# A change to a kernel

A Trainium2 kernel in Tile for eight cores. Each change is traced through the code before it is run; then its result is given, and at the end why.

## The inputs

From the reference program:

~~~python
kernel_name = 'mk_macaron_d1_jaxref_r8_86c20f'
~~~

The reference program's inputs, by name, type and shape, before any split over the cores:

~~~text
L0_attn_x: bfloat16 [4, 512, 512]
L0_attn_Wqkv: bfloat16 [512, 384]
L0_attn_bqkv: bfloat16 [384]
L0_attn_Wo: bfloat16 [128, 512]
L0_attn_bo: bfloat16 [512]
L0_ffn_router_w: bfloat16 [512, 16]
L0_ffn_router_b: bfloat16 [16]
L0_ffn_router_bias: bfloat16 [16]
L0_ffn_ew1: bfloat16 [16, 512, 128]
L0_ffn_eb1: bfloat16 [16, 128]
L0_ffn_ew2: bfloat16 [16, 512, 128]
L0_ffn_eb2: bfloat16 [16, 128]
L0_ffn_ew3: bfloat16 [16, 128, 512]
L0_ffn_eb3: bfloat16 [16, 512]
L0_ffn_sw1: bfloat16 [512, 256]
L0_ffn_sb1: bfloat16 [256]
L0_ffn_sw2: bfloat16 [512, 256]
L0_ffn_sb2: bfloat16 [256]
L0_ffn_sw3: bfloat16 [256, 512]
L0_ffn_sb3: bfloat16 [512]
~~~

## The kernel

This version passes the check below.

~~~python
import concourse.bass as bass
from concourse import mybir
from concourse.libnrt import ArmIdentity, get_dma_mask_from_physical, logical_to_physical_core_id
import ml_dtypes
import numpy as np
BF = mybir.dt.bfloat16
F32 = mybir.dt.float32
U32 = mybir.dt.uint32
ALU = mybir.AluOpType
ACT = mybir.ActivationFunctionType
AX = mybir.AxisListType
ET = mybir.EngineType
CORE = (ET.PE, ET.Activation, ET.DVE)
E = 16
D = 512
NBASE = 3
NEAR = 8
LEVELS = ((3,), (4,), (5,), (6,), (7,), (8, 9), (10, 11), (12, 13, 14, 15))
def input_shard_spec():
    return {"L0_attn_x": (("core_a", "core_b"), "hbm", None)}
def kernel(tc, ins, outs):
    nc = tc.nc
    out = outs[0]
    g = {k[3:]: v for k, v in ins.items()}
    with (
        tc.sbuf_pool(name="const", bufs=1) as cp,
        tc.sbuf_pool(name="work", bufs=2) as wp,
        tc.sbuf_pool(name="big", bufs=1) as bp,
        tc.psum_pool(name="ps", bufs=2) as pp,
        tc.manual_schedule(engines=set(CORE)),
    ):
        x0 = [bp.tile([128, D], BF, name=f"x0_{j}") for j in range(2)]
        xv = g["attn_x"][0, :, :].rearrange("(p j) d -> j p d", j=2)
        nc.sync.dma_start(out=x0[0][:], in_=xv[0])
        nc.scalar.dma_start(out=x0[1][:], in_=xv[1])
        rb = cp.tile([128, E], BF, name="rb")
        nc.scalar.dma_start(out=rb[:], in_=g["ffn_router_b"][:].partition_broadcast(128))
        rbias = cp.tile([128, E], BF, name="rbias")
        nc.scalar.dma_start(out=rbias[:], in_=g["ffn_router_bias"][:].partition_broadcast(128))
        cst = np.zeros((128, 273), dtype=np.float32)
        cst[:, :128] = np.eye(128)
        cst[:, 128:144] = np.arange(16)
        cst[:, 144] = np.arange(128)
        cst[:, 145:273] = 2 * np.eye(128)
        ident = cp.tile([128, 273], BF, name="ident")
        nc.scalar.dma_start(out=ident[:], in_=nc.inline_tensor(cst.astype(ml_dtypes.bfloat16), name="cst")[:, :])
        nc.scalar.preload_act_table_set("exp_and_others")
        rw = cp.tile([128, 4, E], BF, name="rw")
        nc.sync.dma_start(out=rw[:], in_=g["ffn_router_w"][:, :].rearrange("(p k) e -> p k e", k=4))
        sw1 = cp.tile([128, 4, 256], BF, name="sw1")
        sw2 = cp.tile([128, 4, 256], BF, name="sw2")
        sw3 = cp.tile([128, 2, D], BF, name="sw3")
        sb = cp.tile([128, 2, 2], BF, name="sb")
        eb12 = cp.tile([16, 2, 128], BF, name="eb12")
        nc.sync.dma_start(out=eb12[:, 0, :], in_=g["ffn_eb1"][:, :])
        nc.sync.dma_start(out=eb12[:, 1, :], in_=g["ffn_eb2"][:, :])
        nc.sync.dma_start(out=sw1[:], in_=g["ffn_sw1"][:, :].rearrange("(p k) i -> p k i", k=4))
        nc.sync.dma_start(out=sw2[:], in_=g["ffn_sw2"][:, :].rearrange("(p k) i -> p k i", k=4))
        mhalf = cp.tile([128, 2], F32, name="mhalf")
        nc.gpsimd.memset(mhalf[:], -0.5)
        b3 = cp.tile([17, D], BF, name="b3")
        rows = cp.tile([1, 384], BF, name="rows")
        wqkv = cp.tile([128, 4, 384], BF, name="wqkv")
        wo = cp.tile([128, D], BF, name="wo")
        bo = cp.tile([128, D], BF, name="bo")
        nc.gpsimd.dma_start(out=sb[:, 0, :], in_=g["ffn_sb1"][:].rearrange("(p k) -> p k", k=2))
        nc.gpsimd.dma_start(out=sb[:, 1, :], in_=g["ffn_sb2"][:].rearrange("(p k) -> p k", k=2))
        ones = cp.tile([128, 512], BF, name="ones")
        nc.vector.memset(ones[:], 1.0)
        gT = cp.tile([17, 256], BF, name="gT")
        nc.vector.memset(gT[:], 1.0)
        w1 = [cp.tile([128, 4, 128], BF, name=f"w1_{s}") for s in range(E)]
        w2 = [cp.tile([128, 4, 128], BF, name=f"w2_{s}") for s in range(E)]
        w3 = [cp.tile([128, D], BF, name=f"w3_{s}") for s in range(E)]
        w3l = [bp.tile([128, D], BF, name=f"w3l{i}") for i in range(2)]
        hT = {k: bp.tile([128, 256], BF, name="h%s%d" % k) for k in [("s", 0), ("s", 1)] + [("e", i) for i in range(NBASE)]}
        for i in range(NBASE, E):
            hT["e", i] = hT["e", NBASE - 1]
        iota = ident[:, 128:144]
        scale = 128 ** -0.5
        def warm(n):
            wt = pp.tile([128, 512], F32, name="wt", tag="hp", bufs=4)
            for _ in range(n):
                nc.tensor.matmul(wt[:], ones[:, 0:128], ones[:], start=True, stop=True)
        def stats(x, mv):
            st = wp.tile([128, 6], F32, name="st", tag="st")
            nc.vector.bn_stats(st[:], x[:])
            return lambda: nc.vector.bn_aggr(mv, st[:])
        def layernorm_T(xt, eps, stats_fill=None, fill=None, n_warm=0):
            mv = wp.tile([128, 2, 2], F32, name="mv", tag="mv")
            xT = wp.tile([128, 4, 256], BF, name="xT", tag="xT")
            aggr = [stats(xt[j], mv[:, j, :]) for j in range(2)]
            for a in aggr:
                a()
            rstd = wp.tile([128, 2], F32, name="rstd", tag="rstd")
            nmr = wp.tile([128, 1], F32, name="nmr", tag="nmr")
            ve = wp.tile([128, 2], F32, name="ve", tag="ve")
            nc.vector.tensor_scalar(ve[:], mv[:, :, 1], eps, None, ALU.add)
            pw = nc.gpsimd.tensor_tensor(rstd[:], ve[:], mhalf[:], ALU.pow)
            more = stats_fill(pw) if stats_fill else None
            nc.vector.scalar_tensor_tensor(nmr[:], mv[:, 0, 0:1], -1.0, rstd[:, 0:1], ALU.mult, ALU.mult)
            xn = [wp.tile([128, D], BF, name=f"xn{j}", tag=f"xn{j}") for j in range(2)]
            tp = [pp.tile([128, 4, 128], BF, name="tp", tag="misc", bufs=2) for j in range(2)]
            nc.vector.tensor_scalar(xn[1][:], xt[1][:], mv[:, 1, 0:1], rstd[:, 1:2], ALU.subtract, ALU.mult)
            nc.scalar.activation(xn[0][:], xt[0][:], ACT.Identity, bias=nmr[:], scale=rstd[:, 0:1])
            if more:
                more()
            if fill:
                fill()
            warm(n_warm)
            for j in (1, 0):
                xk = xn[j][:].rearrange("t (p k) -> t k p", k=4)
                for k in range(4):
                    nc.tensor.transpose(tp[j][:, k, :], xk[:, k, :], ident[:, 0:128])
            nc.vector.tensor_copy(xT[:, :, 128:256], tp[1][:])
            nc.scalar.copy(xT[:, :, 0:128], tp[0][:])
            return xT
        order = cp.tile([128, E], U32, name="order")
        sbf = cp.tile([128, 4], F32, name="sbf")
        def sort(pw):
            sl = cp.tile([128, E], F32, name="sl")
            key = cp.tile([128, E], F32, name="key")
            left = cp.tile([128, E], F32, name="left")
            bm = cp.tile([128, 1], F32, name="bm")
            nc.vector.tensor_reduce(bm[:], rb[:], AX.X, ALU.max)
            nc.vector.tensor_scalar(bm[:], bm[:], -0.5, 5.0, ALU.mult, ALU.add)
            nc.scalar.activation(key[:], rb[:], ACT.Tanh, bias=bm[:], scale=0.5)
            nc.vector.scalar_tensor_tensor(key[:], key[:], 0.5, rbias[:], ALU.mult, ALU.add)
            nc.vector.max(sl[:, 0:8], key[:])
            nc.vector.max_index(order[:, 0:8], sl[:, 0:8], key[:])
            def fetch(s0):
                reg = nc.values_load_multi_w_load_instructions(order[0:1, s0:s0 + 8], engines=[ET.SP], min_val=0, max_val=E - 1,
                                                               skip_runtime_bounds_check_because="indices into a row of 16")[1]
                for i in range(8):
                    e, s = reg[i], s0 + i
                    nc.sync.dma_start(out=w1[s][:], in_=g["ffn_ew1"][bass.ds(e, 1), :, :].rearrange("e (p k) i -> p (e k) i", k=4))
                    nc.sync.dma_start(out=w2[s][:], in_=g["ffn_ew2"][bass.ds(e, 1), :, :].rearrange("e (p k) i -> p (e k) i", k=4))
                    nc.sync.dma_start(out=w3[s][:], in_=g["ffn_ew3"][bass.ds(e, 1), :, :].rearrange("e p d -> p (e d)"))
                    if s == 0:
                        nc.sync.dma_start(out=sw3[:], in_=g["ffn_sw3"][:, :].rearrange("(p k) i -> p k i", k=2))
            fetch(0)
            with tc.issue_after(pw.ins):
                nc.gpsimd.dma_start(out=b3[0:16, :], in_=g["ffn_eb3"][:, :])
                nc.gpsimd.dma_start(out=b3[16:17, :], in_=g["ffn_sb3"][:].unsqueeze(0))
                nc.gpsimd.dma_start(out=wqkv[:], in_=g["attn_Wqkv"][:, :].rearrange("(p k) i -> p k i", k=4))
                nc.gpsimd.dma_start(out=rows[:], in_=g["attn_bqkv"][:].unsqueeze(0))
                nc.gpsimd.dma_start(out=wo[:], in_=g["attn_Wo"][:, :])
                nc.gpsimd.dma_start(out=bo[:], in_=g["attn_bo"][:].partition_broadcast(128))
                nc.gpsimd.tensor_scalar(sbf[:, 0:2], sb[:, 0, :], 0.5, None, ALU.mult)
                nc.gpsimd.tensor_copy(sbf[:, 2:4], sb[:, 1, :])
            def rest():
                nc.vector.match_replace(left[:], sl[:, 0:8], key[:], -3.0e38)
                nc.vector.max(sl[:, 8:16], left[:])
                nc.vector.max_index(order[:, 8:16], sl[:, 8:16], left[:])
                fetch(8)
            return rest
        oh = cp.tile([16, 16], BF, name="oh")
        ohh = cp.tile([16, 16], BF, name="ohh")
        beyond = cp.tile([16, 16], BF, name="beyond")
        b12 = cp.tile([128, 2, 16], F32, name="b12")
        b1h = cp.tile([128, 16], F32, name="b1h")
        def slot_tables():
            nc.vector.tensor_tensor(oh[:], order[0:16, :], ident[0:16, 144:145].to_broadcast([16, 16]), ALU.is_equal)
            rank = cp.tile([16, 17], F32, name="rank")
            nc.vector.tensor_tensor(rank[:, 0:16], oh[:], iota[0:16, :], ALU.mult)
            nc.vector.tensor_scalar(ohh[:], oh[:], 0.5, None, ALU.mult)
            nc.vector.tensor_reduce(rank[:, 16:17], rank[:, 0:16], AX.X, ALU.add)
            nc.vector.tensor_scalar(beyond[:], iota[0:16, :], rank[:, 16:17], None, ALU.is_le)
        def bias_tables():
            nc.scalar.copy(b12[:], bps[:])
            nc.scalar.mul(b1h[:], bps[:, 0, :], 0.5)
        def ffn(xT, phases, finish=None, resid=None, resid2=None, fill=None):
            yp = [pp.tile([128, D], F32, name=f"yp{j}", tag=f"yp{j}", bufs=1) for j in range(2)]
            width = 128 * len(phases[0])
            hs = {}
            def cols(ph):
                return slice(ph * width, (ph + 1) * width)
            def first_layer(ph, kind, i):
                hp = pp.tile([128, 2, width], F32, name="hp", tag="hp", bufs=4)
                for m in range(2):
                    for k in range(4):
                        if kind == "s":
                            w = (sw1, sw2)[m][:, k, :].rearrange("p (q s) -> p s q", s=2)[:, i, :]
                        else:
                            w = (w1, w2)[m][i][:, k, :]
                        nc.tensor.matmul(hp[:, m, :], w, xT[:, k, cols(ph)], start=(k == 0), stop=(k == 3))
                hs[kind, i] = (hT[kind, i], sw3[:, i, :] if kind == "s" else w3[i][:])
                return hp
            def tanh(hp, bh):
                th = wp.tile([128, width], F32, name="th", tag="th", bufs=4)
                nc.scalar.activation(th[:], hp[:, 0, :], ACT.Tanh, bias=bh, scale=0.5)
                return th
            def gate_rows(ph, i):
                gb = pp.tile([128, width], F32, name="gb", tag="misc", bufs=2)
                nc.tensor.matmul(gb[:], ohh[:, i:i + 1].to_broadcast([16, 128]), gT[0:16, cols(ph)], start=True, stop=True)
                gs = wp.tile([128, width], F32, name="gs", tag="gs")
                nc.scalar.copy(gs[:], gb[:])
                return gs
            def combine(ph, i, hp, th, gb, meanwhile=None):
                t1 = wp.tile([128, width], F32, name="t1", tag="t1")
                t2 = wp.tile([128, width], F32, name="t2", tag="t2")
                nc.vector.scalar_tensor_tensor(t1[:], hp[:, 0, :], b12[:, 0, i:i + 1], gb, ALU.add, ALU.mult)
                nc.vector.scalar_tensor_tensor(t2[:], hp[:, 1, :], b12[:, 1, i:i + 1], t1[:], ALU.add, ALU.mult)
                if meanwhile:
                    meanwhile()
                nc.vector.scalar_tensor_tensor(hT["e", i][:, cols(ph)], th[:], 1.0, t2[:], ALU.add, ALU.mult)
            def project(kind, i, j):
                h, w = hs[kind, i]
                nc.tensor.matmul(yp[j][:], h[:, j * 128:(j + 1) * 128], w, start=False, stop=False)
            def b3_gate(j):
                nc.tensor.matmul(yp[j][:], gT[:, j * 128:(j + 1) * 128], b3[:], start=not resid, stop=False)
            lp = [pp.tile([128, E], F32, name="lp", tag="misc", bufs=2) for j in range(2)]
            sc = wp.tile([128, 2, E], F32, name="sc", tag="sc")
            i8 = wp.tile([128, 2, 8], U32, name="i8", tag="i8")
            nmx, ex, sm, rs, m8 = ([wp.tile([128, w], F32, name=f"{n}{j}", tag=f"{n}{j}") for j in range(2)]
                                   for n, w in (("nmx", 1), ("ex", E), ("sm", 1), ("rs", 1), ("m8", 8)))
            for j in range(2):
                for k in range(4):
                    nc.tensor.matmul(lp[j][:], xT[:, k, j * 128:(j + 1) * 128], rw[:, k, :], start=(k == 0), stop=False)
                nc.tensor.matmul(lp[j][:], ones[0:1, 0:128], rb[0:1, :], start=False, stop=True)
            for j in range(2):
                nc.vector.tensor_reduce(nmx[j][:], lp[j][:], AX.X, ALU.max, negate=True)
            for j in range(2):
                nc.scalar.activation(ex[j][:], lp[j][:], ACT.Exp, bias=nmx[j][:], accum_out=sm[j][:])
            early = [first_layer(0, "s", 0), first_layer(0, "s", 1)]
            for j in range(2):
                nc.vector.reciprocal(rs[j][:], sm[j][:])
            for j in range(2):
                nc.vector.scalar_tensor_tensor(sc[:, j, :], ex[j][:], rs[j][:], rbias[:], ALU.mult, ALU.add)
            for j in range(2):
                nc.vector.max(m8[j][:], sc[:, j, :])
            for j in range(2):
                nc.vector.max_index(i8[:, j, :], m8[j][:], sc[:, j, :])
            eq = wp.tile([128, 2, 2, E], BF, name="eq", tag="eq")
            for j in range(2):
                nc.vector.tensor_tensor(eq[:, j, :, :], i8[:, j, 0:2].unsqueeze(2).to_broadcast([128, 2, E]),
                                        iota.unsqueeze(1).to_broadcast([128, 2, E]), ALU.is_equal)
            mk = wp.tile([128, 2, E], BF, name="mk", tag="mk")
            nc.vector.tensor_tensor(mk[:], eq[:, :, 0, :], eq[:, :, 1, :], ALU.add)
            gate = wp.tile([128, 2, E], BF, name="gate", tag="gate")
            nc.vector.tensor_tensor(gate[:], mk[:], sc[:], ALU.mult)
            if fill:
                fill()
            if resid:
                for j in range(2):
                    nc.tensor.matmul(yp[j][:], ident[:, 145:273], resid[j][:], start=True, stop=False)
            early.append(first_layer(0, "e", 0))
            if len(phases) == 2:
                early.append(first_layer(0, "e", 1))
            gp = pp.tile([16, 256], BF, name="gp", tag="misc", bufs=2)
            for j in range(2):
                nc.tensor.transpose(gp[:, j * 128:(j + 1) * 128], gate[:, j, :], ident[:, 0:128])
            ce = pp.tile([16, 2], F32, name="ce", tag="misc", bufs=2)
            for ph, js in enumerate(phases):
                for j in js:
                    nc.tensor.matmul(ce[:, ph:ph + 1], mk[:, j, :], ones[:, 0:1], start=(j == js[0]), stop=(j == js[-1]))
            cb = wp.tile([16, 2], BF, name="cb", tag="cb")
            ctl = wp.tile([1, 2, 8], U32, name="ctl", tag="ctl")
            n_ph = len(phases)
            two = n_ph == 2
            def shared_early(i):
                th = tanh(early[i], sbf[:, i:i + 1])
                hb = wp.tile([128, width], F32, name="hb", tag="hb")
                nc.scalar.activation(hb[:], early[i][:, 0, :], ACT.Identity, bias=sbf[:, i:i + 1], scale=0.5)
                return th, hb
            if two:
                for ph in range(2):
                    nc.scalar.copy(w3l[ph][:], w3[2][:])
            for ph, js in enumerate(phases):
                u = [shared_early(0), shared_early(1)]
                if ph == 0:
                    nc.scalar.copy(gT[0:16, :], gp[:])
                    th0 = tanh(early[2], b1h[:, 0:1])
                if resid2 and ph == 0:
                    nc.scalar.copy(resid2[0][0][:], resid2[1][0][:])
                for i in range(2):
                    t = wp.tile([128, width], F32, name="t2", tag="t2")
                    nc.vector.scalar_tensor_tensor(t[:], early[i][:, 1, :], sbf[:, 2 + i:3 + i], u[i][1][:], ALU.add, ALU.mult)
                    nc.vector.scalar_tensor_tensor(hT["s", i][:, cols(ph)], u[i][0][:], 1.0, t[:], ALU.add, ALU.mult)
                    if i == 0 and ph == 0:
                        nc.vector.tensor_copy(cb[:, 0:n_ph], ce[:, 0:n_ph])
                if two:
                    if ph == 1:
                        early += [first_layer(ph, "e", 0), first_layer(ph, "e", 1)]
                    gbt = pp.tile([128, 3, width], F32, name="gbt", tag="misc", bufs=2)
                    for i in range(3):
                        nc.tensor.matmul(gbt[:, i, :], ohh[:, i:i + 1].to_broadcast([16, 128]), gT[0:16, cols(ph)], start=True, stop=True)
                    gst = wp.tile([128, 3, width], F32, name="gst", tag="gst")
                    nc.scalar.copy(gst[:], gbt[:])
                    gbs = [gst[:, i, :] for i in range(3)]
                else:
                    early.append(first_layer(ph, "e", 1))
                    gbs = [gate_rows(ph, 0)[:]]
                if ph == 0:
                    cs = pp.tile([1, 2, 16], F32, name="cs", tag="misc", bufs=2)
                    for i in range(n_ph):
                        nc.tensor.matmul(cs[:, i, :], cb[:, i:i + 1], beyond[:], start=True, stop=True)
                    nc.vector.tensor_copy(ctl[:, 0:n_ph, 0:5], cs[:, 0:n_ph, 3:8])
                    nc.vector.tensor_copy(ctl[:, 0:n_ph, 5:8], cs[:, 0:n_ph, 8:14].rearrange("p h (a b) -> p h a b", b=2)[:, :, :, 0])
                if ph == 1:
                    th0 = tanh(early[2], b1h[:, 0:1])
                th1 = tanh(early[3], b1h[:, 1:2])
                hp2 = first_layer(ph, "e", 2)
                if not two:
                    gbs.append(gate_rows(ph, 1)[:])
                combine(ph, 0, early[2], th0, gbs[0])
                th2 = tanh(hp2, b1h[:, 2:3])
                if resid2 and ph == 0:
                    nc.scalar.copy(resid2[0][1][:], resid2[1][1][:])
                for j in js:
                    b3_gate(j)
                    project("s", 0, j)
                    project("s", 1, j)
                if not two:
                    gbs.append(gate_rows(ph, 2)[:])
                combine(ph, 1, early[3], th1, gbs[1])
                for j in js:
                    project("e", 0, j)
                combine(ph, 2, hp2, th2, gbs[2])
                if not two:
                    nc.scalar.copy(w3l[ph][:], w3[2][:])
                for j in js:
                    project("e", 1, j)
                cond = nc.values_load_multi_w_load_instructions(ctl[0:1, ph, :], engines=CORE, min_val=0, max_val=1024,
                                                                skip_runtime_bounds_check_because="token counts")[1]
                def late(i):
                    with tc.If(cond[i] > 0):
                        for s_ in LEVELS[i]:
                            gb = gate_rows(ph, s_)
                            hp = first_layer(ph, "e", s_)
                            th = tanh(hp, b1h[:, s_:s_ + 1])
                            combine(ph, s_, hp, th, gb[:], lambda: [project("e", s_ - 1, j) for j in js])
                        nc.scalar.copy(w3l[ph][:], w3[s_][:])
                        if i + 1 < len(LEVELS):
                            late(i + 1)
                late(0)
                if ph + 1 < n_ph:
                    early = [first_layer(ph + 1, *k) for k in (("s", 0), ("s", 1))]
                for j in js:
                    nc.tensor.matmul(yp[j][:], hT["e", NBASE - 1][:, j * 128:(j + 1) * 128], w3l[ph][:], start=False, stop=True)
                    if finish:
                        finish(j, yp[j])
            return yp
        x1 = [bp.tile([128, D], F32, name=f"x1_{j}") for j in range(2)]
        warm(18)
        xT = layernorm_T(x0, 1e-5, sort, slot_tables)
        bps = pp.tile([128, 2, 16], F32, name="bps", tag="hp", bufs=4)
        for i in range(2):
            nc.tensor.matmul(bps[:, i, :], eb12[:, i, :], oh[:], start=True, stop=True)
        y = ffn(xT, ((0, 1),), resid=x0, fill=bias_tables)
        qps = pp.tile([128, 2], F32, name="qps", tag="misc", bufs=2)
        for i in range(2):
            nc.tensor.matmul(qps[:, i:i + 1], rows[0:1, 128 * i:128 * (i + 1)], ones[0:1, 0:1], start=True, stop=True)
        qkb = cp.tile([128, 2], F32, name="qkb")
        def qk_bias(pw):
            nc.vector.tensor_scalar(qkb[:, 0:1], qps[:, 0:1], scale, None, ALU.mult)
            nc.vector.tensor_copy(qkb[:, 1:2], qps[:, 1:2])
        xT = layernorm_T(y, 4e-5, qk_bias, n_warm=7)
        x1b = bp.tile([128, 2, D], F32, name="x1b")
        qT = bp.tile([128, 256], BF, name="qT")
        kv = [bp.tile([128, 512], BF, name=f"kv{i}") for i in range(2)]
        hp = [pp.tile([128, 256], F32, name="hp", tag="hp", bufs=4) for i in range(2)]
        vp = pp.tile([128, 2, 128], F32, name="vp", tag="misc", bufs=2)
        def qk_mm(m):
            for k in range(4):
                nc.tensor.matmul(hp[m][:], wqkv[:, k, m * 128:(m + 1) * 128], xT[:, k, :], start=(k == 0), stop=(k == 3))
        qk_mm(1)
        for j in range(2):
            nc.tensor.matmul(vp[:, j, :], ones[0:1, 0:128], rows[0:1, 256:384], start=True, stop=False)
            for k in range(4):
                nc.tensor.matmul(vp[:, j, :], xT[:, k, j * 128:(j + 1) * 128], wqkv[:, k, 256:384], start=False, stop=(k == 3))
        qk_mm(0)
        nc.vector.tensor_scalar(kv[0][:, 0:256], hp[1][:], qkb[:, 1:2], None, ALU.add)
        nc.scalar.copy(kv[0][:, 256:512], vp[:].rearrange("p j d -> p (j d)"))
        nc.vector.tensor_scalar(qT[:], hp[0][:], scale, qkb[:, 0:1], ALU.mult, ALU.add)
        for j in range(2):
            nc.scalar.mul(x1[j][:], y[j][:], 0.5)
        pieces = ((0, 0, D), (1, 0, D // 2), (1, D // 2, D))
        gath = [bp.tile([128, 7, b - a], BF, name=f"gath{i}") for i, (j, a, b) in enumerate(pieces)]
        res = [bp.tile([128, b - a], BF, name=f"res{i}") for i, (j, a, b) in enumerate(pieces)]
        pid = nc.sync.partition_id()
        o = out[:, :, :].rearrange("b (h p j) d -> j (b h) p d", h=2, j=2)
        with tc.collective(replica_groups=[list(range(8))], shared_outs=[kv[1][:]] + [t[:] for t in gath], sems=4) as cc:
            recv = cc.sems[0]
            for arm in tc.SwitchCoreId([ET.Pool], n=128):
                me = arm.logical % 8
                peer = logical_to_physical_core_id(arm.logical - me + (me ^ 1), 0)
                mask = get_dma_mask_from_physical(arm.pa.phys, peer)
                cc.remote_dma(kv[1][:], kv[0][:], remote_sem=recv, pid=peer % 8, routing_id=arm.pa.rid, dma_engine_mask=mask)
                cc.wait_inc(recv, bin(mask).count("1"), acquire=[kv[1][:]])
            hi = [bp.tile([128, D], BF, name=f"hi{j}") for j in range(2)]
            lo = [bp.tile([128, D], BF, name=f"lo{j}") for j in range(2)]
            for j in range(2):
                nc.gpsimd.tensor_tensor(x1b[:, j, :], x1[j][:], bo[:], ALU.add)
                nc.scalar.copy(hi[j][:], x1b[:, j, :])
                nc.gpsimd.tensor_tensor(lo[j][:], x1b[:, j, :], hi[j][:], ALU.subtract)
            pT = bp.tile([128, 4, 256], BF, name="pT")
            rsum = wp.tile([128, 2], F32, name="rsum", tag="rsum")
            rinv = wp.tile([128, 2], F32, name="rinv", tag="rinv")
            pf = [wp.tile([128, 512], F32, name=f"pf{j}", tag=f"pf{j}", bufs=1) for j in range(2)]
            nm = wp.tile([128, 2, 3], F32, name="nm", tag="nm")
            sp = [pp.tile([128, 512], F32, name="sp", tag="hp", bufs=4) for j in range(2)]
            p = [wp.tile([128, 512], BF, name=f"p{j}", tag=f"p{j}") for j in range(2)]
            tp = [pp.tile([128, 4, 128], BF, name="tp", tag="misc", bufs=2) for j in range(2)]
            def scores(j, h):
                nc.tensor.matmul(sp[j][:, h * 256:(h + 1) * 256], qT[:, j * 128:(j + 1) * 128], kv[h][:, 0:256], start=True, stop=True)
            def row_max(j, h):
                nc.vector.tensor_reduce(nm[:, j, h:h + 1], sp[j][:, h * 256:(h + 1) * 256], AX.X, ALU.max, negate=True)
            for h in range(2):
                for j in range(2):
                    scores(j, h)
                if h == 0:
                    warm(3)
                for j in range(2):
                    row_max(j, h)
            for j in range(2):
                nc.vector.tensor_tensor(nm[:, j, 2:3], nm[:, j, 0:1], nm[:, j, 1:2], ALU.min)
                nc.scalar.activation(pf[j][:], sp[j][:], ACT.Exp, bias=nm[:, j, 2:3], accum_out=rsum[:, j:j + 1])
            for j in range(2):
                nc.vector.reciprocal(rinv[:, j:j + 1], rsum[:, j:j + 1])
                nc.vector.tensor_scalar(p[j][:], pf[j][:], rinv[:, j:j + 1], None, ALU.mult)
            ap = [pp.tile([128, D], F32, name=f"ap{j}", tag=f"yp{j}", bufs=1) for j in range(2)]
            for j in range(2):
                for k, t in enumerate((hi[j], lo[j])):
                    nc.tensor.matmul(ap[j][:], ident[:, 0:128], t[:], start=(k == 0), stop=False)
            warm(2)
            for j in range(2):
                for k in range(4):
                    nc.tensor.transpose(tp[j][:, k, :], p[j][:, k * 128:(k + 1) * 128], ident[:, 0:128])
                nc.vector.tensor_copy(pT[:, :, j * 128:(j + 1) * 128], tp[j][:])
            op = pp.tile([128, 256], F32, name="op", tag="misc", bufs=2)
            oT = bp.tile([128, 256], BF, name="oT")
            x2 = [bp.tile([128, D], F32, name=f"x2_{j}") for j in range(2)]
            for j in range(2):
                c = slice(j * 128, (j + 1) * 128)
                for k in range(4):
                    nc.tensor.matmul(op[:, c], kv[k // 2][:, 256 + (k % 2) * 128:256 + (k % 2 + 1) * 128], pT[:, k, c], start=(k == 0), stop=(k == 3))
                nc.scalar.copy(oT[:, c], op[:, c])
            for j in range(2):
                nc.tensor.matmul(ap[j][:], oT[:, j * 128:(j + 1) * 128], wo[:], start=False, stop=True)
            def finish2(j, yp):
                for i, (jj, a, b) in enumerate(pieces):
                    if jj == j:
                        nc.vector.scalar_tensor_tensor(res[i][:], yp[:, a:b], 0.5, x2[j][:, a:b], ALU.mult, ALU.add)
                for i, (jj, a, b) in enumerate(pieces):
                    if jj == j:
                        send(i, j, a, b)
            def send(i, j, a, b):
                for arm in tc.SwitchCoreId([ET.Pool], n=128):
                    me = arm.logical % 8
                    base = arm.logical - me
                    root = logical_to_physical_core_id(base, 0)
                    if me:
                        mask = get_dma_mask_from_physical(arm.pa.phys, root)
                        cc.remote_dma(gath[i][:, me - 1, :], res[i][:], remote_sem=cc.sems[1 + i], pid=root % 8, routing_id=arm.pa.rid, dma_engine_mask=mask)
                    else:
                        n = sum(bin(get_dma_mask_from_physical(logical_to_physical_core_id(base + r, 0), root)).count("1") for r in range(1, 8))
                        cc.wait_inc(cc.sems[1 + i], n, acquire=[gath[i][:]])
                nc.sync.dma_start(out=o[j, 0, :, a:b], in_=res[i][:], cond=(pid == 0))
                nc.sync.dma_start(out=o[j, 1:8, :, a:b].rearrange("r p f -> p r f"), in_=gath[i][:], cond=(pid == 0))
            xT = layernorm_T(ap, 1e-5, n_warm=10)
            ffn(xT, ((0,), (1,)), finish2, resid2=(x2, ap))
~~~

## The check

Each version is built for the chip and then run in the instruction-level simulator with its race detector on. The run must end, and the outputs must be finite and agree with the reference within bounds. A version can fail by a data race, a semaphore race, a deadlock, NaN or inf, wrong values, a read of memory that it has not written, or a refusal by the build. The simulator fills memory that was never written with NaN and refuses most reads of bytes that still belong to an earlier tile. Tile gives a tile its slot at its first write; tiles of one tag take their slots in the order in which the code first writes them, while other ready work may be reordered; a deadlock over slots is found when the kernel is built. The race detector takes semaphore waits and drains, with what follows from them, as order. Queue order serves between TensorE's matmuls and transposes, except in the row-tile case below; on another engine it does not order a compute instruction's write after an earlier compute instruction's read, whatever the distance. It also counts as data races, when nothing orders them, two engines on one PSUM bank and 32-partition quadrant, reads included; two matmuls from different row tiles of one tiling mode into one bank and quadrant; and two Pool instructions in which different Q7 cores both read or both write the same 16 partitions, the cores being counted from each operand's start partition. A wait on an engine's compute instruction covers its earlier compute instructions. Most reads of SBUF or PSUM bytes last written under another tensor's name are refused, padding included.

## Change 1, to the kernel above

~~~diff
--- before.py
+++ after.py
@@ -175,8 +175,9 @@
             hs = {}
             def cols(ph):
                 return slice(ph * width, (ph + 1) * width)
-            def first_layer(ph, kind, i):
-                hp = pp.tile([128, 2, width], F32, name="hp", tag="hp", bufs=4)
+            def first_layer(ph, kind, i, hp=None):
+                if hp is None:
+                    hp = pp.tile([128, 2, width], F32, name="hp", tag="hp", bufs=4)
                 for m in range(2):
                     for k in range(4):
                         if kind == "s":
@@ -204,6 +205,14 @@
                 if meanwhile:
                     meanwhile()
                 nc.vector.scalar_tensor_tensor(hT["e", i][:, cols(ph)], th[:], 1.0, t2[:], ALU.add, ALU.mult)
+            def combine_all(ph, items):
+                ts = [[wp.tile([128, width], F32, name=f"c{a}{n}", tag=f"c{a}{n}", bufs=1) for a in range(2)] for n in range(len(items))]
+                for (i, hp, th, gs), (t1, t2) in zip(items, ts):
+                    nc.vector.scalar_tensor_tensor(t1[:], hp[:, 0, :], b12[:, 0, i:i + 1], gs, ALU.add, ALU.mult)
+                for (i, hp, th, gs), (t1, t2) in zip(items, ts):
+                    nc.vector.scalar_tensor_tensor(t2[:], hp[:, 1, :], b12[:, 1, i:i + 1], t1[:], ALU.add, ALU.mult)
+                for (i, hp, th, gs), (t1, t2) in zip(items, ts):
+                    nc.vector.scalar_tensor_tensor(hT["e", i][:, cols(ph)], th[:], 1.0, t2[:], ALU.add, ALU.mult)
             def project(kind, i, j):
                 h, w = hs[kind, i]
                 nc.tensor.matmul(yp[j][:], h[:, j * 128:(j + 1) * 128], w, start=False, stop=False)
@@ -263,16 +272,11 @@
                 hb = wp.tile([128, width], F32, name="hb", tag="hb")
                 nc.scalar.activation(hb[:], early[i][:, 0, :], ACT.Identity, bias=sbf[:, i:i + 1], scale=0.5)
                 return th, hb
-            if two:
-                for ph in range(2):
-                    nc.scalar.copy(w3l[ph][:], w3[2][:])
             for ph, js in enumerate(phases):
                 u = [shared_early(0), shared_early(1)]
                 if ph == 0:
                     nc.scalar.copy(gT[0:16, :], gp[:])
                     th0 = tanh(early[2], b1h[:, 0:1])
-                if resid2 and ph == 0:
-                    nc.scalar.copy(resid2[0][0][:], resid2[1][0][:])
                 for i in range(2):
                     t = wp.tile([128, width], F32, name="t2", tag="t2")
                     nc.vector.scalar_tensor_tensor(t[:], early[i][:, 1, :], sbf[:, 2 + i:3 + i], u[i][1][:], ALU.add, ALU.mult)
@@ -288,6 +292,8 @@
                     gst = wp.tile([128, 3, width], F32, name="gst", tag="gst")
                     nc.scalar.copy(gst[:], gbt[:])
                     gbs = [gst[:, i, :] for i in range(3)]
+                    if resid2 and ph == 0:
+                        nc.scalar.copy(resid2[0][0][:], resid2[1][0][:])
                 else:
                     early.append(first_layer(ph, "e", 1))
                     gbs = [gate_rows(ph, 0)[:]]
@@ -303,7 +309,8 @@
                 hp2 = first_layer(ph, "e", 2)
                 if not two:
                     gbs.append(gate_rows(ph, 1)[:])
-                combine(ph, 0, early[2], th0, gbs[0])
+                if not two:
+                    combine(ph, 0, early[2], th0, gbs[0])
                 th2 = tanh(hp2, b1h[:, 2:3])
                 if resid2 and ph == 0:
                     nc.scalar.copy(resid2[0][1][:], resid2[1][1][:])
@@ -313,12 +320,19 @@
                     project("s", 1, j)
                 if not two:
                     gbs.append(gate_rows(ph, 2)[:])
-                combine(ph, 1, early[3], th1, gbs[1])
+                if two:
+                    combine_all(ph, [(0, early[2], th0, gbs[0]), (1, early[3], th1, gbs[1]), (2, hp2, th2, gbs[2])])
+                else:
+                    combine(ph, 1, early[3], th1, gbs[1])
                 for j in js:
                     project("e", 0, j)
-                combine(ph, 2, hp2, th2, gbs[2])
+                if not two:
+                    combine(ph, 2, hp2, th2, gbs[2])
                 if not two:
                     nc.scalar.copy(w3l[ph][:], w3[2][:])
+                if ph + 1 < n_ph:
+                    pair = pp.tile([128, 2, 2, width], F32, name="pair", tag="hp", bufs=4)
+                    early = [first_layer(ph + 1, "s", i, pair[:, i, :, :]) for i in range(2)]
                 for j in js:
                     project("e", 1, j)
                 cond = nc.values_load_multi_w_load_instructions(ctl[0:1, ph, :], engines=CORE, min_val=0, max_val=1024,
@@ -334,8 +348,6 @@
                         if i + 1 < len(LEVELS):
                             late(i + 1)
                 late(0)
-                if ph + 1 < n_ph:
-                    early = [first_layer(ph + 1, *k) for k in (("s", 0), ("s", 1))]
                 for j in js:
                     nc.tensor.matmul(yp[j][:], hT["e", NBASE - 1][:, j * 128:(j + 1) * 128], w3l[ph][:], start=False, stop=True)
                     if finish:
@@ -375,12 +387,12 @@
         nc.vector.tensor_scalar(qT[:], hp[0][:], scale, qkb[:, 0:1], ALU.mult, ALU.add)
         for j in range(2):
             nc.scalar.mul(x1[j][:], y[j][:], 0.5)
-        pieces = ((0, 0, D), (1, 0, D // 2), (1, D // 2, D))
+        pieces = ((0, 0, D), (1, 0, D))
         gath = [bp.tile([128, 7, b - a], BF, name=f"gath{i}") for i, (j, a, b) in enumerate(pieces)]
         res = [bp.tile([128, b - a], BF, name=f"res{i}") for i, (j, a, b) in enumerate(pieces)]
         pid = nc.sync.partition_id()
         o = out[:, :, :].rearrange("b (h p j) d -> j (b h) p d", h=2, j=2)
-        with tc.collective(replica_groups=[list(range(8))], shared_outs=[kv[1][:]] + [t[:] for t in gath], sems=4) as cc:
+        with tc.collective(replica_groups=[list(range(8))], shared_outs=[kv[1][:]] + [t[:] for t in gath], sems=3) as cc:
             recv = cc.sems[0]
             for arm in tc.SwitchCoreId([ET.Pool], n=128):
                 me = arm.logical % 8
@@ -458,5 +470,7 @@
                         cc.wait_inc(cc.sems[1 + i], n, acquire=[gath[i][:]])
                 nc.sync.dma_start(out=o[j, 0, :, a:b], in_=res[i][:], cond=(pid == 0))
                 nc.sync.dma_start(out=o[j, 1:8, :, a:b].rearrange("r p f -> p r f"), in_=gath[i][:], cond=(pid == 0))
+            for i in range(2):
+                nc.scalar.copy(w3l[i][:], w3[2][:])
             xT = layernorm_T(ap, 1e-5, n_warm=10)
             ffn(xT, ((0,), (1,)), finish2, resid2=(x2, ap))
~~~

### Trace

1. The hunks in order.
   - `first_layer` takes an optional `hp` (PSUM, tag `hp`).
   - `combine_all` is new, with six tiles `c00` to `c12` in `wp`, `bufs=1`, [128, 128] F32.
   - The `if two` copies into `w3l` leave `ffn`, and the copy of `ap[0]` into `x2[0]` leaves its old place.
   - That `x2[0]` copy returns after `nc.scalar.copy(gst[:], gbt[:])`.
   - `combine(ph, 0, ...)` becomes `not two` only.
   - For `two`, `combine_all` replaces the three combines. A tile `pair` (tag `hp`) takes both shared first layers of the next phase before `late(0)`.
   - The old refill of `early` after `late(0)` goes.
   - `pieces` goes from three to two and `sems` from 4 to 3.
   - `w3l[0]` and `w3l[1]` are filled from `w3[2]` before the third layernorm.

2. `hp` argument: `pair[:, i, :, :]` is a view [128, 2, 128]. `hp[:, m, :]` gives [128, 128], the same operand shape as before. Later users, `early[i][:, 0, :]` and `early[i][:, 1, :]`, index the view the same way. `hs["s", i]` receives the same pair of objects in either phase, so setting it early changes nothing.

3. Bytes of `pair`: 2 x 2 x 128 x 4 = 2048, exactly one bank. The `hp` tag already has 2 x 256 x 4 = 2048 in the first `ffn`. Banks: `hp` 4, `misc` 2, `yp0` and `yp1` 1 each, 8 in all, unchanged.

4. Does a start flag in `pair` destroy a partial sum? Four groups go into the bank: (i=0,m=0), (0,1), (1,0), (1,1), each of four matmuls, k=0 with start. The Trainium skill (PSUM) says that `first_mm` clears written-bits over the whole bank and quadrants, not the data. Each group ends before the next one starts, so only finished sums lose their bits. Nothing accumulates onto them later.

5. Does `pair` find a slot? Phase 0 of the second `ffn` writes `hp` tiles s0, s1, e0, e1, filling four slots. `hp2` takes the slot of s0, whose readers (two activations, one DVE product) come before it in the code. `pair` takes that of s1, whose last reader is the DVE line for i=1, also earlier. Neither waits on anything behind it on the PE queue: those DVE lines need only `u`, made from s0 and s1.

6. Do the tiles in `late(0)` starve while `pair` stays live? `pair` is read only in phase 1, after the nest. Levels 3 to 15 write 13 `hp` tiles, one per expert, each released after its tanh and combine inside its own level. When the nest begins, e0, e1 and `hp2` are released by `combine_all`, leaving three slots. Tile s_=3 takes one, s_=4 another, and by s_=15 earlier ones have been returned. A strict rotation would reach the slot of `pair` at the fourth tile (s_=6) and stall. Slots, however, are taken from a pool of free ones, and a free one always exists. This is the one new lifetime across the `If` nest, and it closes on that allocation rule.

7. Phase 1: `pair` 1 slot, then e0, e1 and `hp2` make four. No fifth is needed while `pair` lives, and the late tiles come after the three have been combined.

8. Bank sharing among readers of `pair`: in phase 1, ACT reads `early[1][:, 0, :]` for `u[1]` while DVE may already be ready for `early[0][:, 1, :]`, which needs only `u[0]`. Before, these lay in different banks; now they share one. The Trainium skill (PSUM) counts even two reads by two engines in one bank and quadrant as a collision. Both accesses belong to one tile, and Tile serialises any same-bank pair of two engines within a tensor. The existing `combine` depends on the same tracking: `t1` reads `hp[:, 0, :]` without needing `th`, while ACT's tanh reads that same region. The order thus comes from tracked bank dependences. Closed.

9. The same holds for PE: writes of (i=1) and ACT's read of (i=0) are in one bank, with all writes earlier in the code. The read waits for them.

10. `combine_all`, phase 0: items (0, early[2], th0), (1, early[3], th1), (2, hp2, th2). Three writes of `t1`, three of `t2`, three of `hT["e", i]`, each column range 0:128. Every `t1` and `t2` is written before it is read, under its own tag. Each first and second operation has one PSUM tensor input (`hp`); `gs` is SBUF (`gst`) and the bias is an SBUF pointer, so the operands are legal. `th` has four slots: u0, u1, th0, th1, then th2 in the slot of u0, whose reader has gone by. With `bufs=1`, phase 1's first write of `c00` waits for phase 0's reader, an earlier DVE line, by tile release. Growth is 6 x 512 = 3 KiB; the wide tiles seen come nowhere near the limit.

11. Projection order: `project("e", 0, j)` now follows `combine_all`; `project("e", 1, j)` follows the pair matmuls. `hT["e", 2]` is written in `combine_all`, before level s_=3 projects e,2 through its `meanwhile` and then overwrites the aliased buffer. If no level runs, the final matmul reads `hT["e", 2]` with `w3l[ph]`. Values match.

12. `x2[0]`: `ap[0]` shares tag `yp0`, `bufs=1`, with the new `yp[0]`. The first write of `yp[0]` is `b3_gate(0)`, which waits for `ap[0]` to be released by this copy. The copy sits on ACT after `gst`, which needs `gbt`, issued on PE before `b3_gate`. No cycle. `x2[1]` is unmoved and precedes phase 1's `yp[1]`.

13. `w3l`: who fills it for the second `ffn`? The two new copies, from `w3[2]`, loaded long before. `w3l[0]` was read by the first `ffn`'s final matmul; the tracked write-after-read orders the copy. `late` overwrites `w3l[ph]` only afterwards, and the first `ffn` still fills its own in the `not two` branch. Is anything removed left unwritten? No.

14. Pieces: i=0 has j=0, i=1 has j=1, each 0:512. `gath` becomes two tiles [128, 7, 512], the same total bytes; `shared_outs` follows the list. Semaphore indices are 0 for `recv`, then 1 and 2: three used, three made. Each expected count `n` sums over the seven senders, and each sender uses its semaphore once. The output slices cover columns 0:512 for both j.

15. `early` is rebound before `late`, yet `late` reads its own `hp`, not `early`, and `combine_all` has run. At ph=1 the refill is skipped.

16. Forecast: no place ends in a fault. The riskiest new access is the shared bank of `pair`, read by ACT and DVE and held through the late levels. It is closed by per-bank dependences within one tile and by three free `hp` slots for the nest. What doubt remains lies in slot handling across the `If` nest. A pass is expected.

Verdict before the run: it passes the check (chance of passing: 77 in 100).

### Result

The version deadlocked.

~~~text
concourse.bass_interp.DeadlockException: Deadlock detected!
Tile hp_1513 (needed by I-1508, BassTileConditionalBlock from kernel.py::341) is waiting for a slot of tag 'hp' (without tag= or offset=, a tile's tag is its name) of pool 'ps' (bufs=4); only 1 of that tag's slots is held (by pair_1471), but this control-flow block can't start until as many are free as its body uses.
If the tiles on a line above must be live at the same time, raise bufs= for their tag or give some of them another tag.
Core 0, ins I-1797, InstMatmult from kernel.py::352 deadlocked waiting for instruction I-1709, InstTensorScalarPtr from kernel.py::207 to complete in instruction I-1797
Core 0, ins I-1797, InstMatmult from kernel.py::352 deadlocked waiting for instruction I-1665, InstTensorScalarPtr from kernel.py::207 to complete in instruction I-1797
Core 0, ins I-1797, InstMatmult from kernel.py::352 deadlocked waiting for instruction I-1599, InstTensorCopy from kernel.py::347 to complete in instruction I-1797
Core 0, ins I-1797, InstMatmult from kernel.py::352 deadlocked waiting for instruction I-1530, InstTensorCopy from kernel.py::347 to complete in instruction I-1797
Core 0, ins I-1797, InstMatmult from kernel.py::3
~~~

## Trying a fix

The message says that tile `hp_1513`, needed by conditional block I-1508, waits for tag `hp`: only `pair_1471` holds a slot, but the block cannot start until as many are free as its body uses. `late(0)` writes 13 `hp` tiles through four slots, so it likely asks for all four. Phase 0's `pair`, newly written before `late(0)` with `tag="hp"`, is read only in phase 1, behind the block. Hence the cycle; the InstMatmult waits of I-1797 follow from it, and their list is cut off. Step 6 wrongly lets the levels share three slots. While the levels keep tag `hp`, the repair must leave every `hp` slot free at the block. All eight banks are taken, so `pair` gets its own bank and `hp` drops to three everywhere; moving `pair` back would lose the early matmuls.

~~~diff
--- before.py
+++ after.py
@@ -80,5 +80,5 @@
         scale = 128 ** -0.5
         def warm(n):
-            wt = pp.tile([128, 512], F32, name="wt", tag="hp", bufs=4)
+            wt = pp.tile([128, 512], F32, name="wt", tag="hp", bufs=3)
             for _ in range(n):
                 nc.tensor.matmul(wt[:], ones[:, 0:128], ones[:], start=True, stop=True)
@@ -178,5 +178,5 @@
             def first_layer(ph, kind, i, hp=None):
                 if hp is None:
-                    hp = pp.tile([128, 2, width], F32, name="hp", tag="hp", bufs=4)
+                    hp = pp.tile([128, 2, width], F32, name="hp", tag="hp", bufs=3)
                 for m in range(2):
                     for k in range(4):
@@ -332,5 +332,5 @@
                     nc.scalar.copy(w3l[ph][:], w3[2][:])
                 if ph + 1 < n_ph:
-                    pair = pp.tile([128, 2, 2, width], F32, name="pair", tag="hp", bufs=4)
+                    pair = pp.tile([128, 2, 2, width], F32, name="pair", tag="pair", bufs=1)
                     early = [first_layer(ph + 1, "s", i, pair[:, i, :, :]) for i in range(2)]
                 for j in js:
@@ -357,5 +357,5 @@
         warm(18)
         xT = layernorm_T(x0, 1e-5, sort, slot_tables)
-        bps = pp.tile([128, 2, 16], F32, name="bps", tag="hp", bufs=4)
+        bps = pp.tile([128, 2, 16], F32, name="bps", tag="hp", bufs=3)
         for i in range(2):
             nc.tensor.matmul(bps[:, i, :], eb12[:, i, :], oh[:], start=True, stop=True)
@@ -372,5 +372,5 @@
         qT = bp.tile([128, 256], BF, name="qT")
         kv = [bp.tile([128, 512], BF, name=f"kv{i}") for i in range(2)]
-        hp = [pp.tile([128, 256], F32, name="hp", tag="hp", bufs=4) for i in range(2)]
+        hp = [pp.tile([128, 256], F32, name="hp", tag="hp", bufs=3) for i in range(2)]
         vp = pp.tile([128, 2, 128], F32, name="vp", tag="misc", bufs=2)
         def qk_mm(m):
@@ -412,5 +412,5 @@
             pf = [wp.tile([128, 512], F32, name=f"pf{j}", tag=f"pf{j}", bufs=1) for j in range(2)]
             nm = wp.tile([128, 2, 3], F32, name="nm", tag="nm")
-            sp = [pp.tile([128, 512], F32, name="sp", tag="hp", bufs=4) for j in range(2)]
+            sp = [pp.tile([128, 512], F32, name="sp", tag="hp", bufs=3) for j in range(2)]
             p = [wp.tile([128, 512], BF, name=f"p{j}", tag=f"p{j}") for j in range(2)]
             tp = [pp.tile([128, 4, 128], BF, name="tp", tag="misc", bufs=2) for j in range(2)]
~~~

At the block `e0`, `e1` and `hp2` are released by `combine_all`, so all three `hp` slots are free while `pair` keeps its own. Banks stay 3 + 1 + 2 + 2 = 8. The new risk is an earlier wait: in the second `ffn`, `e1` waits for `s0`, whose readers need no later TensorE result; `hp2` then waits for `s1`. In attention `sp` and `wt` need three. A second, hidden fault remains possible, but a pass is likely. Chance of passing: 86 in 100.

The patched version passed the check.

The run confirms that the block starts once `pair` has its own bank and `hp` three slots; it was not run on a chip. How many slots the block asked for before the patch follows from the first message: with one of four held, the three free ones were too few, so it asked for all four. The patch cures the fault and keeps the early matmuls. It gives up the fourth `hp` slot, so in the second `ffn` the first layer `e1` must wait for the readers of `s0`.

## Why change 1 failed

The deciding rule comes from the message and from how Tile schedules: a conditional block is scheduled as one unit, and starts only when its body's slots are free together. Before the change, the refill of `early` stood after `late(0)`, so no `hp` tile whose readers lay behind the block was live when it began.

On a chip. The build stops while the instructions are being ordered, so no program exists and nothing reaches a chip.

The trace in hindsight. Step 6 asked the right question and closed it wrongly: "a free one always exists." It assumed that tiles inside the `If` take and return slots one by one, as in straight-line code. That a conditional block is scheduled as a discrete unit was a reason to test whether its slots must be free together at entry. Step 16 repeated the closure, though it did name slot handling across the nest as the remaining doubt.

Step 5 is sound about where `pair` finds a slot, but it asked only what `pair` waits for, not what then waits for `pair`. Step 7 counted phase 1, while phase 0's block comes first. The bank counts of step 3 and the six 512-byte tiles of step 10 recount correctly. The patched version keeps the total of eight banks and only divides them differently.

To carry over. When a change makes a tile live across a Tile conditional block, count the slots of its tag as though the block took all it can use at entry: a tile held across it and read only after it can stop the block from starting.
